# A change to a kernel

A Trainium2 kernel in raw Bass. Each change is traced through the code before it is run; then its result is given, and at the end why.

## The inputs

From the reference program:

~~~python
kernel_name = 'mk_sandwich_d2_jaxref_r4_fe0d1c'
~~~

The reference program's inputs, by name, type and shape:

~~~text
L0_attn_X: float32 [8, 512, 256]
L0_attn_Wq: float32 [512, 256]
L0_attn_Wk: float32 [512, 256]
L0_attn_Wv: float32 [512, 256]
L0_attn_Wo: float32 [256, 512]
L0_attn_lq1: float32 [16, 16]
L0_attn_lk1: float32 [16, 16]
L0_attn_lq2: float32 [16, 16]
L0_attn_lk2: float32 [16, 16]
L0_attn_rms_scale: float32 [32]
L0_ffn_wqkv: float32 [2, 256, 1536]
L0_ffn_q_scale: float32 [2, 64]
L0_ffn_k_scale: float32 [2, 64]
L0_ffn_wo: float32 [2, 512, 256]
L0_ffn_ln_g: float32 [2, 256]
L0_ffn_ln_b: float32 [2, 256]
L0_ffn_w1: float32 [2, 256, 1364]
L0_ffn_b1: float32 [2, 1364]
L0_ffn_w2: float32 [2, 682, 256]
L0_ffn_b2: float32 [2, 256]
L1_attn_Wqk_t: float32 [256, 256]
L1_attn_Wv_t: float32 [256, 256]
L1_attn_Wo_t: float32 [256, 256]
L1_attn_tau_t: float32 [16, 1, 1]
L1_attn_Wqk_c: float32 [256, 256]
L1_attn_Wv_c: float32 [256, 256]
L1_attn_Wo_c: float32 [256, 256]
L1_attn_tau_c: float32 [8, 1, 1]
L1_attn_ln1_w: float32 [256]
L1_attn_ln1_b: float32 [256]
L1_attn_ln2_w: float32 [256]
L1_attn_ln2_b: float32 [256]
L1_attn_gamma1: float32 [256]
L1_attn_gamma2: float32 [256]
L1_ffn_gate_w: float32 [256, 8]
L1_ffn_w1: float32 [8, 256, 512]
L1_ffn_b1: float32 [8, 512]
L1_ffn_ln1_g: float32 [8, 512]
L1_ffn_ln1_b: float32 [8, 512]
L1_ffn_w2: float32 [8, 512, 256]
L1_ffn_b2: float32 [8, 256]
L1_ffn_ln_g: float32 [256]
L1_ffn_ln_b: float32 [256]
~~~

## The kernel

This version passes the check below. Parts that the changes do not touch are left out, as marked.

~~~python
import concourse.bass as bass
from concourse import mybir
from contextlib import ExitStack
fp32 = mybir.dt.float32
fp32r = mybir.dt.float32r
bf16 = mybir.dt.bfloat16
ALU = mybir.AluOpType
ACT = mybir.ActivationFunctionType
AX = mybir.AxisListType
B, N, D = 8, 512, 256
P = 128
NT = N // P
KD = D // P
EPS = 1e-5
class Stage:
# ... lines 16 to 20 left out
    def sb(self, name, shape, dt=fp32):
        return self.ctx.enter_context(self.nc.sbuf_tensor(self.name + name, shape, dt, side=self.side))
# ... lines 23 to 30 left out
        self.sem = nc.alloc_semaphore(name=name)
        ctx.semaphores.append(self.sem)
        self.per_batch = per_batch
    def at(self, b, k):
        b, ahead = b if isinstance(b, tuple) else (b, 0)
        return b * self.per_batch + (ahead * self.per_batch + k)
# ... lines 37 to 52 left out
        last = nc.vector.bn_stats(stats[:, t, :], src)
    link(last, standing=passed)
    for t in range(len(srcs)):
        last = nc.vector.bn_aggr(mv[:, t, :], stats[:, t, :])
    return last
class InverseRoots:
# ... lines 59 to 65 left out
    def step(self, pool, b, k, out, src, eps, neg_half):
        standing_wait(pool, self.given.sem, self.given.at(b, k + 1), self.passed.sem)
        self.nc.gpsimd.tensor_scalar(out, src, eps, None, ALU.add).then_inc(self.added.sem, 1)
        pool.wait_ge(self.added.sem, self.added.at(b, k + 1))
        self.nc.gpsimd.tensor_tensor(out, out, neg_half, ALU.pow).then_inc(self.ready.sem, 1)
    def wait(self, eng, b, k):
        eng.wait_ge(self.ready.sem, self.ready.at(b, k + 1))
def normalise(nc, dst, src, mv, rstd, t):
    return nc.vector.tensor_scalar(dst, src, mv[:, t, 0:1], rstd[:, t:t + 1], ALU.subtract, ALU.mult)
def column(vec, p=P):
    return vec.rearrange("(n p) -> p n", p=p)
def differential_attention(nc, side, ident, x_dram, out_dram, normed_dram, wq, wk, wv, wo, lam_vecs, rms_scale, con):
    H, DH, M = 16, 16, 2
# ... lines 79 to 84 left out
    TILES = J * 2 * M
# ... lines 86 to 89 left out
    SETS = 3
# ... lines 91 to 112 left out
    sb, signal, ctx = own.sb, own.flag, own.ctx
    def run(following):
# ... lines 115 to 162 left out
        stored, normed_stored = signal("stored", 16), signal("normed_stored", 16)
# ... lines 164 to 192 left out
        def batches(eng, before, body, drain):
# ... lines 194 to 198 left out
            drain(B)
# ... lines 200 to 210 left out
        def _(sp):
# ... lines 212 to 219 left out
            def pack(b, hd):
                slot, j, r = hd % SLOTS, hd // HJ, DH * (hd % HJ)
                for n, pair in enumerate((slice(0, 3, 2), slice(0, 4, 3), slice(1, 3, 1), slice(1, 4, 2))):
                    sp.dma_start(packed_qk[DH * n:DH * (n + 1), :, slot, :, :].bitcast(fp32),
                                 halves[r:r + DH, pair, j, :, :].bitcast(fp32)).then_inc(packed[slot].sem, 16)
# ... lines 225 to 235 left out
            def store(b):
                sp.wait_ge(y_ready.sem, y_ready.at(b, 1))
                sp.dma_start(out_v[b], x_res[:, :, :]).then_inc(stored.sem, 16)
                standing_wait(sp, stored.sem, stored.at(b, 16), passed.sem)
# ... lines 240 to 261 left out
            def drain(b):
                sp.wait_ge(normed_stored.sem, normed_stored.at(b, 0))
                following.ahead_sync(sp)
                store(b - 1)
                store_normed(b - 1)
                sp.wait_ge(normed_stored.sem, normed_stored.at(b, 16))
            batches(sp, before, body, drain)
        @block.gpsimd
        def _(pool):
# ... lines 271 to 295 left out
            def add_residual(b):
                standing_wait(pool, res_loaded.sem, res_loaded.at(b, 16), passed_pool.sem)
                standing_wait(pool, y_normed.sem, y_normed.at(b, 1), passed_pool.sem)
                nc.gpsimd.tensor_tensor(x_res[:, :, :], x_res[:, :, :], y[:, :, :], ALU.add).then_inc(y_ready.sem, 1)
# ... lines 300 to 585 left out
        def _(dve):
# ... lines 587 to 618 left out
            def combine(b, hd, live):
# ... lines 620 to 622 left out
                sums = ps_misc[:, :].rearrange("p (t m d) -> p t m d", t=NT, m=M)
                nc.vector.reciprocal(inv[:, :, :], sums[:, :, :, HV]).then_inc(combined.sem, 1)
# ... lines 625 to 634 left out
                nc.vector.tensor_tensor(o_head, o_head, o_tmp[:, :, :], ALU.add).then_inc(o_ready.sem, 1)
            def sum_squares(b, j):
                dve.wait_ge(osq_ready.sem, osq_ready.at(b, j + 1))
                nc.vector.tensor_reduce(of_group(oss, j), osq[:, :, :].rearrange("p t (h d) -> p t h d", d=HV), AX.X,
                                        ALU.add).then_inc(roots_o.given.sem, 1)
            def norm_heads(b, j):
                roots_o.wait(dve, b, j)
# ... lines 642 to 663 left out
            def norm_output(b, t):
                if t == 0:
                    roots_y.wait(dve, b, 0)
# ... lines 667 to 669 left out
            def add_last(b):
                dve.wait_ge(res_loaded.sem, res_loaded.at(b, 16))
                dve.wait_ge(y_normed.sem, y_normed.at(b, 1))
                nc.vector.tensor_tensor(x_res[:, :, :], x_res[:, :, :], y[:, :, :], ALU.add).then_inc(y_ready.sem, 1)
            def norm_last(b):
                roots_sum.wait(dve, b, 0)
# ... lines 676 to 720 left out
            def set_up():
# ... lines 722 to 728 left out
                nc.vector.tensor_reduce(lam_s[:, :, :], lam_pr.rearrange("p n (h d) -> p n h d", d=DH),
                                        AX.X, ALU.add).then_inc(setup_order.sem, 1)
# ... lines 731 to 739 left out
            def before():
                for t in range(NT):
                    input_stats(0, t)
                roots_in.wait(dve, 0, 0)
# ... lines 744 to 758 left out
def window_attention(nc, side, ident, x_dram, out_dram, layer, w, con):
# ... lines 760 to 765 left out
    BLOCKS = 2 * NT - 1
# ... lines 767 to 772 left out
    SETS = 4
# ... lines 774 to 783 left out
    sb, signal, ctx = own.sb, own.flag, own.ctx
# ... lines 785 to 804 left out
    def run(following):
# ... lines 806 to 823 left out
        sums, inv = sb("sums", [P, SETS, 4]), sb("inv", [P, SETS, 4])
# ... lines 825 to 830 left out
        res_loaded, stored = signal("res_loaded", 16), signal("stored", 16)
# ... lines 832 to 849 left out
        def batches(eng, before, body, drain):
# ... lines 851 to 855 left out
            drain(B)
        block = ctx.enter_context(nc.Block())
        @block.sync
        def _(sp):
# ... lines 860 to 872 left out
            def store(after):
                b = after - 1
                standing_wait(sp, y_ready.sem, y_ready.at(after, 0), passed.sem)
                sp.dma_start(out_v[b], out_sb[:, :, :]).then_inc(stored.sem, 16)
# ... lines 877 to 883 left out
            sp.sem_inc(stored.sem, 16)
# ... lines 885 to 892 left out
            sp.wait_ge(stored.sem, 16 * B)
# ... lines 894 to 933 left out
        def _(pe):
# ... lines 935 to 1078 left out
            def drain(b):
                for s in range(4):
                    step(b, s, (-1,))
            batches(pe, before, body, drain)
        @block.scalar
        def _(act):
# ... lines 1085 to 1116 left out
            def evacuate_probs(b, s, r):
# ... lines 1118 to 1120 left out
                lo, blocks = (0, 3) if s % 2 == 0 else (3, 4)
                nc.scalar.copy(probsT[:, r, lo * P:(lo + blocks) * P], ps_x[:, 0:blocks * P]).then_inc(probsT_ready.sem, 1)
# ... lines 1123 to 1164 left out
            def drain(b):
                for s in range(4):
                    step(b, s, (-1,))
            batches(act, before, body, drain)
        @block.vector
        def _(dve):
# ... lines 1171 to 1178 left out
            def rotate(b, n, first):
# ... lines 1180 to 1194 left out
                nc.vector.tensor_reduce(ss[:, n, :], sq[:, n % 2, :].rearrange("p (h d) -> p h d", d=DH), AX.X,
                                        ALU.add).then_inc(ss_ready.sem, 1)
# ... lines 1197 to 1203 left out
            def add_residual(after, half):
                b = ref(after, -1)
                dve.wait_ge(y_psum.sem, y_psum.at(b, half + 1))
                if half == 0:
                    dve.wait_ge(res_loaded.sem, res_loaded.at(b, 16))
                    dve.wait_ge(stored.sem, stored.at(after, 0))
# ... lines 1210 to 1225 left out
            def invert(b, s):
                dve.wait_ge(probs_ready.sem, probs_ready.at(b, s + 1))
                nc.vector.reciprocal(inv[:, s % SETS, :], sums[:, s % SETS, :]).then_inc(inv_ready.sem, 1)
# ... lines 1229 to 1247 left out
            def drain(b):
                step(b, 0, (-1,))
                following.ahead_vector(dve)
                for s in range(1, 4):
                    step(b, s, (-1,))
            batches(dve, before, body, drain)
# ... lines 1254 to 1256 left out
def gated_ffn(nc, side, ident, y_dram, x_dram, out_dram, layer, w, con, cleared=None):
# ... lines 1258 to 1264 left out
    sb, signal, ctx = own.sb, own.flag, own.ctx
# ... lines 1266 to 1268 left out
    out_sb, yn = sb("out", [P, NT, D]), sb("yn", [P, NT, D])
# ... lines 1270 to 1282 left out
    loaded, stored = signal("loaded", 3 * 16), signal("stored", 16)
# ... lines 1284 to 1300 left out
    for lo, n, at in ((0, 0, 0), (HID, 1, G_AT)):
# ... lines 1302 to 1338 left out
    def norm_input(dve, b):
        roots_in.wait(dve, b, 0)
# ... lines 1341 to 1347 left out
    def run(following):
        ps_a = [ctx.enter_context(nc.psum_tensor(f"f{layer}_ps_a{i}", [P, N], fp32)) for i in range(2)]
        ps_g = [ctx.enter_context(nc.psum_tensor(f"f{layer}_ps_g{i}", [P, N], fp32)) for i in range(2)]
        ps_t = [ctx.enter_context(nc.psum_tensor(f"f{layer}_ps_t{i}", [P, N], fp32)) for i in range(2)]
        ps_y = ctx.enter_context(nc.psum_tensor(f"f{layer}_ps_y", [P, NT, D], fp32))
        block = ctx.enter_context(nc.Block())
        @block.sync
        def _(sp):
            def store(b):
# ... lines 1357 to 1360 left out
                sp.dma_start(out_v[b], out_sb[:, :, :]).then_inc(stored.sem, 16)
                sp.wait_ge(stored.sem, stored.at(b, 16))
# ... lines 1363 to 1391 left out
        def _(pool):
            def norm_output(b):
                roots.step(pool, b, 0, rstd_y[:, :], mv_y[:, :, 1], EPS, neg_half[:, :])
                pool.wait_ge(roots.ready.sem, roots.ready.at(b, 1))
                if b >= 1:
                    pool.wait_ge(stored.sem, stored.at(b - 1, 16))
# ... lines 1398 to 1403 left out
                nc.gpsimd.tensor_tensor(out_sb[:, :, :], out_sb[:, :, :], x_res[:, :, :], ALU.add).then_inc(y_ready.sem, 1)
# ... lines 1405 to 1420 left out
        def _(pe):
            pe.wait_ge(weights_in.sem, 16 * len(loads))
            def turn_input(b):
                pe.wait_ge(hn_ready.sem, hn_ready.at(b, 1))
                for k in range(KD):
                    for t in range(NT):
                        last = nc.tensor.transpose(ps_t[k][:, t * P:(t + 1) * P], hn[:, t, k * P:(k + 1) * P],
                                                   ident[:, :])
                    last.then_inc(hT_psum.sem, 1)
            def hidden(b, c):
# ... lines 1431 to 1440 left out
                for ps, lo, done in ((ps_g, HID, g_psum), (ps_a, 0, a_psum)):
                    for k in range(KD):
                        last = nc.tensor.matmul(ps[c % 2][:, :], w1[:, k, lo + c * P:lo + (c + 1) * P], hT[:, k, :],
# ... lines 1444 to 1446 left out
            for b in range(B):
# ... lines 1448 to 1454 left out
                for c in range(CK):
                    m = part(c)
                    pe.wait_ge(gated_ready.sem, gated_ready.at(b, c + 1))
                    for t in range(NT):
                        last = nc.tensor.matmul(ps_y[:, t, :], gated[0:m, c, t * P:(t + 1) * P], w2[0:m, c, :],
# ... lines 1460 to 1462 left out
        def _(act):
            act.wait_ge(weights_in.sem, 16 * len(loads))
            def evacuate_hT(b):
                if b >= 1:
                    act.wait_ge(a_psum.sem, a_psum.at(b - 1, CK))
                for k in range(KD):
                    act.wait_ge(hT_psum.sem, hT_psum.at(b, k + 1))
                    nc.scalar.activation(hT[:, k, :], ps_t[k][:, :], ACT.Identity, bias=ln[:, 1, k:k + 1],
# ... lines 1471 to 1491 left out
        def _(dve):
            dve.wait_ge(weights_in.sem, 16 * len(loads))
            def output_stats(b):
                row_stats(nc, Order(dve, out_order, b), [yn[:, t, :] for t in range(NT)], stats_y, mv_y,
                          roots.passed_dve.sem).then_inc(roots.given.sem, 1)
            def multiply(b, c):
# ... lines 1498 to 1502 left out
                nc.vector.scalar_tensor_tensor(gated[0:m, c, :], ps_a[c % 2][0:m, :], b1[0:m, 0, c:c + 1],
                                               gelu[0:m, c % 2, :], ALU.add, ALU.mult).then_inc(gated_ready.sem, 1)
            def add_output(b):
                dve.wait_ge(y_psum.sem, y_psum.at(b, 1))
                dve.wait_ge(biased.sem, biased.at(b, 1))
                if LAST:
                    if b >= 1:
                        dve.wait_ge(normed.sem, normed.at(b - 1, 1))
                    nc.vector.tensor_tensor(yn[:, :, :], y_res[:, :, :], ps_y[:, :, :], ALU.add).then_inc(y_taken.sem, 1)
                    dve.wait_ge(y_taken.sem, y_taken.at(b, 1))
                else:
                    if b >= 1:
                        dve.wait_ge(stored.sem, stored.at(b - 1, 16))
                    out = following.handed if b == B - 1 else out_sb
                    nc.vector.tensor_tensor(out[:, :, :], y_res[:, :, :], ps_y[:, :, :], ALU.add).then_inc(y_ready.sem, 1)
                    dve.wait_ge(y_ready.sem, y_ready.at(b, 1))
                    dve.sem_inc(y_taken.sem, 1)
            for b in range(B):
                for c in range(CK):
# ... lines 1522 to 1528 left out
                    if c == 4:
                        dve.wait_ge(y_res_in.sem, y_res_in.at(b, 16))
                        nc.vector.tensor_tensor(y_res[:, :, :], y_res[:, :, :],
                                                b2[:, :].unsqueeze(1).to_broadcast([P, NT, D]), ALU.add)\
# ... lines 1533 to 1536 left out
            def norm_last(b):
                roots.wait(dve, b, 0)
                out = following.handed
                for t in range(NT):
                    last = normalise(nc, out[:, t, :], yn[:, t, :], mv_y, rstd_y, t)
# ... lines 1542 to 1544 left out
                nc.vector.tensor_tensor(out[:, :, :], out[:, :, :], x_res[:, :, :], ALU.add).then_inc(y_ready.sem, 1)
# ... lines 1546 to 1551 left out
def diffusion_attention(nc, side, ident, x_dram, out_dram, w, con):
# ... lines 1553 to 1614 left out
    sb, signal, ctx = own.sb, own.flag, own.ctx
# ... lines 1616 to 1670 left out
    def norm_in(pool, b):
# ... lines 1672 to 1678 left out
        nc.gpsimd.tensor_scalar(var_in[:, :], var_in[:, :], EPS, None, ALU.add).then_inc(in_order.sem, 1)
# ... lines 1680 to 1712 left out
        last = nc.vector.bn_stats(stats_in[:, t, :], x_in[:, t, :])
# ... lines 1714 to 1733 left out
    def run(following):
# ... lines 1735 to 1764 left out
        res_loaded, stored = signal("res_loaded", 16), signal("stored", 16)
# ... lines 1766 to 1790 left out
        def batches(eng, before, body, drain):
# ... lines 1792 to 1796 left out
            drain(B)
# ... lines 1798 to 1801 left out
        def _(sp):
            def pack(b, j, prior):
# ... lines 1804 to 1806 left out
                for r in range(HG):
                    hd, at = HG * j + r, ROWS * r
                    for n, pair in enumerate((slice(0, 3, 2), slice(1, 3, 1))):
                        sp.dma_start(packed_qk[ROWS * n:ROWS * (n + 1), :, hd, :].bitcast(fp32),
                                     halves[at:at + ROWS, pair, j % 2, :].bitcast(fp32)).then_inc(packed[hd].sem, 16)
# ... lines 1812 to 1818 left out
            def store(b):
                standing_wait(sp, y_ready.sem, y_ready.at(b, 1), passed.sem)
                sp.dma_start(out_v[b], x_res[:, :, :]).then_inc(stored.sem, 16)
                standing_wait(sp, stored.sem, stored.at(b, 16), passed.sem)
# ... lines 1823 to 1865 left out
        def _(pool):
# ... lines 1867 to 1882 left out
            def norm_output(b):
# ... lines 1884 to 1890 left out
                nc.gpsimd.tensor_tensor(x_res[:, :, :], x_res[:, :, :], y[:, :, :], ALU.add).then_inc(y_ready.sem, 1)
# ... lines 1892 to 1910 left out
            def drain(b):
                following.early_scatter(pool, 0, 0, 2 * NT)
                following.early_root(pool, 2)
                following.early_scatter(pool, 1, 0, 5)
                root_between(b - 1)
                following.ahead_root(pool)
                following.early_scatter(pool, 1, 5, 2 * NT)
                following.early_scatter(pool, 2, 0, 2 * NT)
                roots.step(pool, b - 1, 1, rstd[:, :], mv[:, :, 1], EPS, neg_half[:, :])
                standing_wait(pool, roots.ready.sem, roots.ready.at(b - 1, 2), passed_pool.sem)
            batches(pool, lambda: None, lambda b, live: turn_last(b) if X in live else body(b, live), drain)
# ... lines 1922 to 2273 left out
        def _(dve):
# ... lines 2275 to 2333 left out
            def add_outputs(b, half, kind, psum, added):
# ... lines 2335 to 2337 left out
                nc.vector.tensor_tensor(h[:, 2 * half:2 * half + 2, :], h[:, 2 * half:2 * half + 2, :],
                                        bank(kind, half)[:, :].rearrange("p (t d) -> p t d", d=D), ALU.add)\
# ... lines 2340 to 2350 left out
            def norm_between(b, prior):
                roots.wait(dve, b, 0)
                if prior:
                    dve.wait_ge(hT2_psum.sem, hT2_psum.at(ref(b, -1), KD))
                for t in range(NT):
                    last = normalise(nc, hn2[:, t, :], h[:, t, :], mv, rstd, t)
# ... lines 2357 to 2366 left out
            def channel_logits(b):
                dve.wait_ge(norms_psum.sem, norms_psum.at(b, 1))
                nc.vector.tensor_tensor(logits[:, :, :], logits[:, :, :],
                                        bank("d", 0)[:, 0:KD * P].rearrange("p (k d) -> p k d", k=KD),
                                        ALU.add).then_inc(norms_read.sem, 1)
                dve.wait_ge(norms_read.sem, norms_read.at(b, 1))
                for c in range(KD):
                    last = nc.vector.scalar_tensor_tensor(logits[:, c, :], logits[:, c, :], tau_c[:, c:c + 1],
                                                          block_mask[:, :], ALU.mult, ALU.add)
# ... lines 2376 to 2453 left out
            def norm_last(b):
                roots.wait(dve, b, 1)
                for t in range(NT):
                    last = normalise(nc, y[:, t, :], h[:, t, :], mv, rstd, t)
                last.then_inc(y_normed.sem, 1)
                dve.wait_ge(y_normed.sem, y_normed.at(b, 1))
                nc.vector.tensor_tensor(following.handed[:, :, :], x_res[:, :, :], y[:, :, :], ALU.add).then_inc(y_ready.sem, 1)
            def drain(b):
                for s in range(STEPS):
                    step(b, s, (-1, Y))
                norm_last(b - 1)
            batches(dve, before, body, drain)
# ... lines 2466 to 2469 left out
def expert_mixture(nc, side, ident, x_dram, out_dram, sorted_dram, mixed_dram, w, con):
    E, H = 8, 512
    KH = H // P
    TILES = B * NT
    ROWS = B * N
    BLOCKS = 2 * TILES + E - 1
    SPARE = E * ROWS
    HOLD = 4
    EARLY = 3
    own = Stage(nc, "d_", side)
    sb, signal, ctx = own.sb, own.flag, own.ctx
# ... lines 2481 to 2490 left out
    block_starts, numbers, up_to = sb("block_starts", [P, TILES]), sb("numbers", [P, BLOCKS]), sb("up_to", [P, E, E])
# ... lines 2492 to 2494 left out
    place, pair = sb("place", [P, B, 2 * NT], mybir.dt.uint32), sb("pair", [P, B, 2, NT])
# ... lines 2496 to 2516 left out
    tiles = lambda b: slice(b * NT, (b + 1) * NT)
# ... lines 2518 to 2544 left out
    def norm_input(dve, b):
        roots_in.wait(dve, turn_of(b), 0)
        for t in range(NT):
            last = normalise(nc, h[b][:, t, 1:D + 1], x[b][:, t, :], mv_in, rstd_in, t)
# ... lines 2549 to 2563 left out
        last = nc.vector.bn_stats(early_stats[:, t, :], lent_x[c % 2][:, t, :])
# ... lines 2565 to 2572 left out
    def early_norm(dve, c, half):
        if half == 0:
# ... lines 2575 to 2577 left out
            early_roots.wait(dve, c, 0)
            nc.vector.tensor_copy(lent_h[c][:, :, 0], goals[:, tiles(c)])
        for t in (2 * half, 2 * half + 1):
            last = normalise(nc, lent_h[c][:, t, 1:D + 1], lent_x[c % 2][:, t, :], early_mv[:, c, :, :],
# ... lines 2582 to 2602 left out
    def early_select(dve, c, scores):
# ... lines 2604 to 2613 left out
        nc.vector.tensor_tensor(pair[:, c, 1, :], early_best[:, :, 1], early_best[:, :, 0], ALU.subtract)\
# ... lines 2615 to 2629 left out
        for t in range(NT):
            nc.vector.tensor_tensor(counts[:, c * NT + t + 1, :], counts[:, c * NT + t, :], early_chosen[:, t, :], ALU.add)\
              .then_inc(early_counted.sem, 1)
            dve.wait_ge(early_counted.sem, early_counted.at(c, t + 1))
    def early_exponential(act, c):
        act.wait_ge(early_given.sem, early_given.at(c, 1))
        nc.scalar.activation(pair[:, c, 1, :], pair[:, c, 1, :], ACT.Exp).then_inc(early_exp.sem, 1)
# ... lines 2637 to 2642 left out
    def early_places(dve, c, ranks):
        dve.wait_ge(early_ranked.sem, early_ranked.at(c, 1))
        nc.vector.tensor_tensor(early_slots[:, :, :], ranks[:, 0:NT * E].rearrange("p (t e) -> p t e", e=E),
                                regions[:, :].unsqueeze(1).to_broadcast([P, NT, E]), ALU.add).then_inc(early_rank_read.sem, 1)
        dve.wait_ge(early_exp.sem, early_exp.at(c, 1))
        nc.vector.tensor_scalar(pair[:, c, 0, :], pair[:, c, 1, :], 1.0, None, ALU.add).then_inc(early_slot.sem, 1)
# ... lines 2649 to 2653 left out
        nc.vector.tensor_reduce(early_place[:, :], early_picked[:, :, :, :].rearrange("p k t e -> p (k t) e"), AX.X, ALU.add)\
          .then_inc(early_slot.sem, 1)
        nc.vector.reciprocal(pair[:, c, 0, :], pair[:, c, 0, :]).then_inc(early_slot.sem, 1)
        dve.wait_ge(early_slot.sem, early_slot.at(c, 5))
        nc.vector.tensor_copy(place[:, c, :], early_place[:, :]).then_inc(early_placed.sem, 1)
        nc.vector.tensor_tensor(pair[:, c, 1, :], pair[:, c, 1, :], pair[:, c, 0, :], ALU.mult).then_inc(early_paired.sem, 1)
# ... lines 2660 to 2668 left out
    def run(following):
# ... lines 2670 to 2683 left out
        done = sb("done", [P, BLOCKS, E])
        expert_f, behind = sb("expert_f", [P, BLOCKS]), sb("behind", [1, BLOCKS])
        row_f = sb("row_f", [1, BLOCKS])
        plan_f, plan = sb("plan_f", [1, 2, BLOCKS]), sb("plan", [1, 2, BLOCKS], mybir.dt.int32)
# ... lines 2688 to 2697 left out
        got = sb("got", [P, 3, NT, 2, D])
        yn, last_norm = sb("yn", [P, 2, NT, D]), sb("last_norm", [P, 2, NT, D])
        ln_g, ln_b = sb("ln_g", [P, D]), sb("ln_b", [P, D])
        stats_out, mv_out, rstd_out = (sb("stats_out", [P, 2, NT, 6]), sb("mv_out", [P, NT, 2]), sb("rstd_out", [P, NT]))
        mv_sum, rstd_sum = sb("mv_sum", [P, 2, NT, 2]), sb("rstd_sum", [P, 2, NT])
        neg_mean, shift = sb("neg_mean", [P, NT]), sb("shift", [P, NT])
        ps_z, ps_t, ps_h, ps_y = ([ctx.enter_context(nc.psum_tensor(f"d_ps_{name}{i}", [P, H], fp32)) for i in range(2)]
# ... lines 2705 to 2716 left out
        rows_in, w1_in, w2_in, y_stored = ([signal(f"{name}{i}", 16) for i in range(HOLD)]
                                           for name in ("rows_in", "w1_in", "w2_in", "y_stored"))
        rT_psum, rT_ready = signal("rT_psum"), signal("rT_ready")
        z_psum, z_read, z_linked = signal("z_psum"), signal("z_read"), signal("z_linked")
        roots = InverseRoots(ctx, nc, "d_roots", 1)
        zn_ready, znT_psum, g_ready = signal("zn_ready"), signal("znT_psum"), signal("g_ready")
# ... lines 2723 to 2734 stand in the diff
        block = ctx.enter_context(nc.Block())
        @block.sync
        def _(sp):
            for b in range(EARLY + 1, B - 1):
                sp.dma_start(x[b][:, :, :], x_v[b]).then_inc(x_loaded[b].sem, 16)
            for dst, src in biases:
# ... lines 2741 to 2767 left out
            for s in range(BLOCKS + 2):
                if HOLD <= s < BLOCKS:
                    load_first(s)
                if s < BLOCKS:
                    load_rows(s)
                if 0 <= s - 2 < BLOCKS:
                    load_second(s - 2)
# ... lines 2775 to 2787 stand in the diff
                load_results(b)
            for i in range(2):
                sp.wait_ge(stored[i].sem, stored[i].at(B // 2, 0))
        @block.gpsimd
        def _(pool):
# ... lines 2793 to 2799 left out
            def find_goals(j):
# ... lines 2801 to 2803 left out
                to = slice(j % GOALS, j % GOALS + 1)
                nc.gpsimd.tensor_scalar(goal_f[:, to], rows[:, j % HOLD, D + 1:D + 2], expert_f[:, j:j + 1],
                                        rows[:, j % HOLD, 0:1], ALU.is_equal, ALU.add).then_inc(goal_added.sem, 1)
                pool.wait_ge(goal_added.sem, goal_added.at(j, 1))
                if j >= GOALS:
                    pool.wait_ge(y_stored[j % HOLD].sem, y_stored[j % HOLD].at(j // HOLD - 1, 0))
# ... lines 2810 to 2812 left out
            def send(j):
                pool.wait_ge(y_ready.sem, y_ready.at(j, 1))
                pool.wait_ge(goal_ready.sem, goal_ready.at(j, 1))
                if j >= HOLD:
                    pool.wait_ge(y_stored[j % HOLD].sem, y_stored[j % HOLD].at(j // HOLD, 0))
                nc.gpsimd.indirect_dma_start(
                    mixed_dram[:, :], bass.IndirectOffsetOnAxis(ap=goal[:, j % GOALS:j % GOALS + 1], axis=0),
                    y[:, j % HOLD, :], None).then_inc(y_stored[j % HOLD].sem, 16)
# ... lines 2821 to 2830 left out
            for j in range(2):
                find_goals(j)
            for s in range(BLOCKS + 3):
                if s < BLOCKS:
                    roots.step(pool, s, 0, rstd[:, s % 2, :], mv[:, s % 2, 1:2], EPS, neg_half[:, 0:1])
                if 0 <= s - 3:
# ... lines 2837 to 2848 stand in the diff
                nc.gpsimd.tensor_tensor(shift[:, :], neg_mean[:, :], rstd_out[:, :], ALU.mult).then_inc(shifted.sem, 1)
            def add_input(b):
                pool.wait_ge(out_normed.sem, out_normed.at(b, 1))
                nc.gpsimd.tensor_tensor(last_norm[:, b % 2, :, :], last_norm[:, b % 2, :, :], x[b][:, :, :], ALU.add)\
                  .then_inc(out_ready.sem, 1)
            for s in range(B + 2):
                if s < B:
# ... lines 2856 to 2862 stand in the diff
            pe.wait_ge(gates_in.sem, 16 * len(gates))
            def turn_input(b):
                n = turn_of(b)
                pe.wait_ge(h_ready.sem, h_ready.at(n, 1))
                for k in range(KD):
                    if n >= 2:
                        pe.wait_ge(hT_ready.sem, hT_ready.at(n - 2, k + 1))
                    for t in range(NT):
                        last = nc.tensor.transpose((ps_z, ps_t)[n % 2][k][:, t * P:(t + 1) * P],
                                                   h[b][:, t, 1 + k * P:1 + (k + 1) * P], ident[:, :])
                    last.then_inc(hT_psum.sem, 1)
            def weigh_gates(b):
# ... lines 2875 to 2878 left out
                for t in range(NT):
                    for k in range(KD):
                        last = nc.tensor.matmul(ps_y[n % 2][:, t * E:(t + 1) * E], hT[:, n % 2, k, t * P:(t + 1) * P],
                                                gate_w[:, k, :], start=k == 0, stop=k == KD - 1)
                last.then_inc(gates_psum.sem, 1)
            def rank(b):
# ... lines 2885 to 2888 left out
                nc.tensor.matmul(ps_h[n % 2][:, 0:NT * E], before_me[:, :],
                                 chosen[:, n % 2, :, :].rearrange("p t e -> p (t e)"), start=True, stop=False)
                nc.tensor.matmul(ps_h[n % 2][:, 0:NT * E], ones[:, :],
# ... lines 2892 to 2899 left out
            nc.tensor.matmul(ps_t[0][:, 0:E], ones[:, :], counts[:, TILES, :], start=True, stop=True)\
              .then_inc(total_psum.sem, 1)
            def turn_rows(j):
# ... lines 2903 to 2907 left out
                for k in range(KD):
                    last = nc.tensor.transpose(ps_h[j % 2][:, k * P:(k + 1) * P], rows[:, j % HOLD, 1 + k * P:1 + (k + 1) * P],
                                               ident[:, :])
                last.then_inc(rT_psum.sem, 1)
            def hidden(j):
# ... lines 2913 to 2916 left out
                for k in range(KD):
                    last = nc.tensor.matmul(ps_z[j % 2][:, :], rT[:, j % 2, k, :], w1[:, j % HOLD, k * H:(k + 1) * H],
                                            start=k == 0, stop=k == KD - 1)
                last.then_inc(z_psum.sem, 1)
            def turn_hidden(j):
# ... lines 2922 to 2926 left out
                for c in range(KH):
                    last = nc.tensor.transpose(ps_t[j % 2][:, c * P:(c + 1) * P], zn[:, j % 2, c * P:(c + 1) * P],
                                               ident[:, :])
                last.then_inc(znT_psum.sem, 1)
            def output(j):
# ... lines 2932 to 2934 left out
                for c in range(KH):
                    last = nc.tensor.matmul(ps_y[j % 2][:, 0:D], gT[:, j % 2, c, :], w2[:, j % HOLD, c * D:(c + 1) * D],
# ... lines 2937 to 2939 left out
            for s in range(BLOCKS + 3):
                if s + 1 < BLOCKS:
                    turn_rows(s + 1)
                if s < BLOCKS:
                    hidden(s)
                if 0 <= s - 2 < BLOCKS:
                    turn_hidden(s - 2)
# ... lines 2947 to 2953 stand in the diff
                if b < EARLY:
# ... lines 2955 to 2966 stand in the diff
            def evacuate_hT(b):
                n = turn_of(b)
                if n >= 2:
                    act.wait_ge(gates_psum.sem, gates_psum.at(n - 2, 1))
                for k in range(KD):
                    act.wait_ge(hT_psum.sem, hT_psum.at(n, k + 1))
                    nc.scalar.copy(hT[:, n % 2, k, :], (ps_z, ps_t)[n % 2][k][:, :]).then_inc(hT_ready.sem, 1)
            def weigh_pair(b):
                act.wait_ge(pair_ready.sem, pair_ready.at(turn_of(b), 1))
                nc.scalar.activation(pair[:, b, 1, :], pair[:, b, 1, :], ACT.Exp).then_inc(exp_ready.sem, 1)
# ... lines 2977 to 2981 left out
            def evacuate_rows(j):
# ... lines 2983 to 2985 left out
                nc.scalar.copy(rT[:, j % 2, :, :].rearrange("p k n -> p (k n)"), ps_h[j % 2][:, 0:KD * P])\
                  .then_inc(rT_ready.sem, 1)
            def activate(j):
# ... lines 2989 to 2992 left out
                for c in range(KH):
                    gain, bias = (w2[:, j % HOLD, KH * D + n * KH + c:KH * D + n * KH + c + 1] for n in range(2))
                    last = nc.scalar.activation(gT[:, j % 2, c, :], ps_t[j % 2][:, c * P:(c + 1) * P], ACT.Gelu,
# ... lines 2996 to 2998 left out
            for s in range(BLOCKS + 2):
                if s + 1 < BLOCKS:
                    evacuate_rows(s + 1)
                if 0 <= s - 2 < BLOCKS:
                    activate(s - 2)
            def weigh(b, k):
                act.wait_ge(got_in[b % 3].sem, got_in[b % 3].at(b // 3 + 1, 0))
                for t in range(NT):
                    last = nc.scalar.activation(got[:, b % 3, t, k, :], got[:, b % 3, t, k, :], ACT.Identity,
                                                scale=pair[:, b, k, t:t + 1])
                last.then_inc(weighted.sem, 1)
            def norm_output(b):
                act.wait_ge(shifted.sem, shifted.at(b, 1))
                act.wait_ge(out_scaled.sem, out_scaled.at(b, 1))
                if b >= 2:
                    act.wait_ge(stored[b % 2].sem, stored[b % 2].at(b // 2, 0))
                for t in range(NT):
                    last = nc.scalar.activation(last_norm[:, b % 2, t, :], yn[:, b % 2, t, :], ACT.Identity,
                                                bias=shift[:, t:t + 1], scale=rstd_out[:, t:t + 1])
                last.then_inc(out_normed.sem, 1)
# ... lines 3019 to 3030 stand in the diff
        @block.vector
        def _(dve):
            dve.wait_ge(gates_in.sem, 16 * len(gates))
            def select(b):
                n = turn_of(b)
                link = Order(dve, select_order, n)
                dve.wait_ge(gates_psum.sem, gates_psum.at(n, 1))
                nc.vector.tensor_copy(logits[:, :, :].rearrange("p t e -> p (t e)"), ps_y[n % 2][:, 0:NT * E])\
# ... lines 3039 to 3045 left out
                nc.vector.tensor_tensor(pair[:, b, 1, :], best[:, :, 1], best[:, :, 0], ALU.subtract)\
# ... lines 3047 to 3059 left out
                for t in range(NT):
                    at = (EARLY + n) * NT + t
                    nc.vector.tensor_tensor(counts[:, at + 1, :], counts[:, at, :], chosen[:, n % 2, t, :],
                                            ALU.add).then_inc(counted.sem, 1)
                    dve.wait_ge(counted.sem, counted.at(n, t + 1))
                link.close()
            def find_places(b):
                n = turn_of(b)
                dve.wait_ge(rank_psum.sem, rank_psum.at(n, 1))
                nc.vector.tensor_tensor(slots[:, :, :], ps_h[n % 2][:, 0:NT * E].rearrange("p (t e) -> p t e", e=E),
                                        regions[:, :].unsqueeze(1).to_broadcast([P, NT, E]), ALU.add)\
                  .then_inc(rank_read.sem, 1)
                dve.wait_ge(exp_ready.sem, exp_ready.at(n, 1))
                nc.vector.tensor_scalar(pair[:, b, 0, :], pair[:, b, 1, :], 1.0, None, ALU.add).then_inc(slot_order.sem, 1)
# ... lines 3074 to 3078 left out
                nc.vector.reciprocal(pair[:, b, 0, :], pair[:, b, 0, :]).then_inc(slot_order.sem, 1)
                nc.vector.tensor_reduce(place_f[:, b, :], picked[:, :, :, :].rearrange("p k t e -> p (k t) e"), AX.X, ALU.add)\
# ... lines 3081 to 3083 left out
                nc.vector.tensor_tensor(pair[:, b, 1, :], pair[:, b, 1, :], pair[:, b, 0, :], ALU.mult)\
# ... lines 3085 to 3105 left out
            link(nc.vector.tensor_copy(total[:, :], ps_t[0][:, 0:E]))
            link(nc.vector.tensor_tensor(over[:, :, :], total[:, :].unsqueeze(2).to_broadcast([P, E, TILES]),
                                         block_starts[:, :].unsqueeze(1).to_broadcast([P, E, TILES]), ALU.is_gt))
            link(nc.vector.tensor_reduce(blocks[:, :], over[:, :, :], AX.X, ALU.add))
            link(nc.vector.tensor_tensor(summed[:, :, :], up_to[:, :, :], blocks[:, :].unsqueeze(1).to_broadcast([P, E, E]),
                                         ALU.mult))
            link(nc.vector.tensor_reduce(ends[:, :], summed[:, :, :], AX.X, ALU.add))
            link(nc.vector.tensor_tensor(done[:, :, :], numbers[:, :].unsqueeze(2).to_broadcast([P, BLOCKS, E]),
                                         ends[:, :].unsqueeze(1).to_broadcast([P, BLOCKS, E]), ALU.is_ge))
            link(nc.vector.tensor_reduce(expert_f[:, :], done[:, :, :], AX.X, ALU.add))
            link(nc.vector.tensor_tensor(done[0:1, :, :], done[0:1, :, :],
                                         blocks[0:1, :].unsqueeze(1).to_broadcast([1, BLOCKS, E]), ALU.mult))
            link(nc.vector.tensor_reduce(behind[:, :], done[0:1, :, :], AX.X, ALU.add))
# ... lines 3119 to 3121 left out
            link(nc.vector.scalar_tensor_tensor(row_f[:, :], expert_f[0:1, :], float(ROWS), row_f[:, :], ALU.mult, ALU.add))
# ... lines 3123 to 3127 left out
            def take_hidden(j):
                e = dve.value_load(plan[0:1, 0, j:j + 1], min_val=0, max_val=E - 1)
                dve.wait_ge(z_psum.sem, z_psum.at(j, 1))
                nc.vector.tensor_tensor(z[:, j % 2, :], ps_z[j % 2][:, :], b1[:, bass.ds(e * H, H)], ALU.add)\
# ... lines 3132 to 3136 left out
            def normalise_hidden(j):
                roots.wait(dve, j, 0)
# ... lines 3139 to 3143 left out
            def take_output(j):
                e = dve.value_load(plan[0:1, 0, j:j + 1], min_val=0, max_val=E - 1)
                dve.wait_ge(y_psum.sem, y_psum.at(j, 1))
                if j >= HOLD:
                    dve.wait_ge(y_stored[j % HOLD].sem, y_stored[j % HOLD].at(j // HOLD, 0))
                nc.vector.tensor_tensor(y[:, j % HOLD, :], ps_y[j % 2][:, 0:D], b2[:, bass.ds(e * D, D)], ALU.add)\
                  .then_inc(y_ready.sem, 1)
            def norm_again(b, t):
                if t == 0:
                    dve.wait_ge(x_again.sem, x_again.at(b, 16))
                last = normalise(nc, h[b][:, t, 1:D + 1], x[b][:, t, :], early_mv[:, b, :, :], early_rstd[:, b, :], t)
                if t == NT - 1:
                    last.then_inc(h_again.sem, 1)
            for s in range(BLOCKS + 4):
                if s < BLOCKS:
                    take_hidden(s)
                if 0 <= s - 1 < BLOCKS:
                    normalise_hidden(s - 1)
                if 0 <= s - 3 < BLOCKS:
# ... lines 3163 to 3170 stand in the diff
                    last = nc.vector.bn_stats(stats_out[:, 0, t, :], sums(b, t))
                last.then_inc(sum_linked.sem, 1)
                dve.wait_ge(sum_linked.sem, sum_linked.at(b, 1))
                for t in range(NT):
                    last = nc.vector.bn_aggr(mv_sum[:, b % 2, t, :], stats_out[:, 0, t, :])
                last.then_inc(roots_sum.given.sem, 1)
            def scale_output(b):
                roots_sum.wait(dve, b, 0)
                if b >= 2:
                    dve.wait_ge(out_normed.sem, out_normed.at(b - 2, 1))
                for t in range(NT):
                    last = nc.vector.scalar_tensor_tensor(yn[:, b % 2, t, :], sums(b, t), mv_sum[:, b % 2, t, 0:1], ln_g[:, :],
# ... lines 3183 to 3185 left out
                for t in range(NT):
                    last = nc.vector.scalar_tensor_tensor(yn[:, b % 2, t, :], yn[:, b % 2, t, :], rstd_sum[:, b % 2, t:t + 1],
                                                          ln_b[:, :], ALU.mult, ALU.add)
                last.then_inc(out_scaled.sem, 1)
                dve.wait_ge(out_scaled.sem, out_scaled.at(b, 1))
            def output_stats(b):
                for t in range(NT):
                    last = nc.vector.bn_stats(stats_out[:, 1, t, :], yn[:, b % 2, t, :])
                last.then_inc(out_linked.sem, 1)
                dve.wait_ge(out_linked.sem, out_linked.at(b, 1))
                if b >= 1:
                    dve.wait_ge(shifted.sem, shifted.at(b - 1, 1))
# ... lines 3198 to 3209 stand in the diff
    own.lend, own.early_load, own.early_statistics, own.early_root, own.early_norm = (lend, early_load, early_statistics,
                                                                                      early_root, early_norm)
    own.early_turn, own.early_copy, own.early_weigh, own.early_select = early_turn, early_copy, early_weigh, early_select
    own.early_exponential, own.early_rank, own.early_places = early_exponential, early_rank, early_places
    own.early_scatter, own.early_landed = early_scatter, early_landed
    own.early_copied, own.early_read, own.early_rank_read = early_copied, early_read, early_rank_read
    return own
def build(nc, a, con, out):
# ... lines 3218 to 3223 left out
    mixed = nc.dram_tensor("mixed_dram", (4 * P + 2 * B * N, D), fp32).ap()
# ... lines 3225 to 3254 left out
    before, own = np.where(k < q, low, 0.0), np.where(k > q, low, 0.0)
# ... lines 3256 to 3279 left out
def kernel(**inputs):
# ... lines 3281 to 3306 left out
    return r.results[0]["out_0_dram"]
~~~

## The check

Each version is built for the chip and then run in the instruction-level simulator with its race detector on. The run must end, and the outputs must be finite and agree with the reference within bounds. A version can fail by a data race, a semaphore race, a deadlock, NaN or inf, wrong values, a read of memory that it has not written, or a refusal by the build. The simulator fills memory that was never written with NaN and refuses most reads of bytes that still belong to an earlier tile.

## Change 1, to the kernel above

~~~diff
--- before.py
+++ after.py
@@ -2723,12 +2723,13 @@
         y_psum, y_ready = signal("y_psum"), signal("y_ready")
         goal_added, goal_ready = signal("goal_added"), signal("goal_ready")
         got_in, weighted, sum_psum = [signal(f"got_in{i}", 16) for i in range(3)], signal("weighted", 2), signal("sum_psum")
+        first_half, first_added = signal("first_half", 16), signal("first_added", 2)
         sum_linked, out_linked, scaled_once, out_scaled = signal("sum_linked"), signal("out_linked"), signal("scaled_once"), signal("out_scaled")
         roots_sum, roots_out = InverseRoots(ctx, nc, "d_roots_sum", 1), InverseRoots(ctx, nc, "d_roots_out", 1)
         mean_taken, shifted, out_normed, out_ready = (signal("mean_taken"), signal("shifted"), signal("out_normed"),
                                                       signal("out_ready"))
         stored = [signal(f"stored{i}", 16) for i in range(2)]
-        sums = lambda b, t: (ps_z, ps_t, ps_h, ps_y)[b % 4][t // 2][:, t % 2 * D:(t % 2 + 1) * D]
+        sums = lambda b, t: h[0][:, t, 1:D + 1] if b == 0 else (ps_z, ps_t, ps_h, ps_y)[b % 4][t // 2][:, t % 2 * D:(t % 2 + 1) * D]
         biases = [(b1[:, :], w["b1"].rearrange("e h -> (e h)").partition_broadcast(P)),
                   (b2[:, :], w["b2"].rearrange("e d -> (e d)").partition_broadcast(P)),
                   (ln_g[:, :], w["ln_g"].partition_broadcast(P)), (ln_b[:, :], w["ln_b"].partition_broadcast(P))]
@@ -2775,13 +2776,16 @@
                 if s % 16 == 8 and s // 16 < EARLY:
                     load_again(s // 16)
             def load_results(b):
-                if b >= 3:
-                    sp.wait_ge(sum_psum.sem, sum_psum.at(b - 3, 1))
+                if b == 3:
+                    sp.wait_ge(first_added.sem, 2)
+                elif b > 3:
+                    sp.wait_ge(sum_psum.sem, sum_psum.at(b - 4, 1))
                 elif b == 1:
                     sp.wait_ge(got_in[0].sem, got_in[0].at(1, 0))
                 lo = HOLD * P + 2 * b * N
-                sp.dma_start(got[:, b % 3, :, :, :], mixed_dram[lo:lo + 2 * N, :].rearrange("(t p k) d -> p t k d", p=P, k=2))\
-                  .then_inc(got_in[b % 3].sem, 16)
+                results = mixed_dram[lo:lo + 2 * N, :].rearrange("(t p k) d -> p t k d", p=P, k=2)
+                parts = slice(0, NT // 2) if b == 0 else slice(0, NT)
+                sp.dma_start(got[:, b % 3, parts, :, :], results[:, parts, :, :]).then_inc(got_in[b % 3].sem, 16)
             for i in range(HOLD):
                 sp.wait_ge(y_stored[i].sem, y_stored[i].at((BLOCKS - 1 - i) // HOLD, 16))
             for b in range(B):
@@ -2837,12 +2841,15 @@
                     send(s - 3)
                 if s + 2 < BLOCKS:
                     find_goals(s + 2)
+            nc.gpsimd.drain()
             def root_of_sum(b):
                 roots_sum.step(pool, b, 0, rstd_sum[:, b % 2, :], mv_sum[:, b % 2, :, 1], EPS, neg_half[:, :])
             def root_of_output(b):
                 if b >= 1:
                     pool.wait_ge(out_normed.sem, out_normed.at(b - 1, 1))
                 roots_out.step(pool, b, 0, rstd_out[:, :], mv_out[:, :, 1], EPS, neg_half[:, :])
+                if b == B - 1:
+                    return
                 nc.gpsimd.tensor_scalar(neg_mean[:, :], mv_out[:, :, 0], -1.0, None, ALU.mult).then_inc(mean_taken.sem, 1)
                 pool.wait_ge(mean_taken.sem, mean_taken.at(b, 1))
                 pool.wait_ge(roots_out.ready.sem, roots_out.ready.at(b, 1))
@@ -2856,7 +2863,7 @@
                     root_of_sum(s)
                 if 0 <= s - 1 < B:
                     root_of_output(s - 1)
-                if s >= 2:
+                if 0 <= s - 2 < B - 1:
                     add_input(s - 2)
         @block.tensor
         def _(pe):
@@ -2947,7 +2954,7 @@
                 if 0 <= s - 3 < BLOCKS:
                     output(s - 3)
             def sum_results(b):
-                if b >= 4:
+                if b >= 5:
                     pe.wait_ge(scaled_once.sem, scaled_once.at(b - 4, 1))
                 elif b == 3:
                     pe.wait_ge(y_ready.sem, y_ready.at(BLOCKS, 0))
@@ -2955,12 +2962,12 @@
                     pe.wait_ge(h_again.sem, h_again.at(b, 1))
                 for k in range(-1, 2):
                     if k >= 0:
-                        pe.wait_ge(weighted.sem, weighted.at(b, k + 1))
+                        pe.wait_ge(weighted.sem, weighted.at(b - 1, k + 1))
                     for t in range(NT):
                         last = nc.tensor.matmul(sums(b, t), ident[:, :], h[b][:, t, 1:D + 1] if k < 0 else got[:, b % 3, t, k, :],
                                                 start=k < 0 and t % 2 == 0, stop=k == 1 and t % 2 == 1)
                 last.then_inc(sum_psum.sem, 1)
-            for b in range(B):
+            for b in range(1, B):
                 sum_results(b)
         @block.scalar
         def _(act):
@@ -3019,12 +3026,17 @@
             def store(b):
                 act.wait_ge(out_ready.sem, out_ready.at(b, 1))
                 act.dma_start(out_v[b], last_norm[:, b % 2, :, :]).then_inc(stored[b % 2].sem, 16)
+            for i in range(HOLD):
+                act.wait_ge(y_stored[i].sem, y_stored[i].at((BLOCKS - 1 - i) // HOLD, 16))
+            act.dma_start(got[:, 0, NT // 2:NT, :, :],
+                          mixed_dram[HOLD * P:HOLD * P + 2 * N, :].rearrange("(t p k) d -> p t k d", p=P, k=2)[:, NT // 2:NT, :, :])\
+               .then_inc(first_half.sem, 16)
             act.wait_ge(paired.sem, paired.at(LATE, 0))
             for s in range(B + 4):
-                if s < B:
+                if 0 < s < B:
                     weigh(s, 0)
                     weigh(s, 1)
-                if 0 <= s - 3 < B:
+                if 0 <= s - 3 < B - 1:
                     norm_output(s - 3)
                 if s >= 4:
                     store(s - 4)
@@ -3163,8 +3175,19 @@
                     take_output(s - 3)
                 if 0 <= s // 16 - 1 < EARLY and s % 16 < NT:
                     norm_again(s // 16 - 1, s % 16)
+            def add_first():
+                dve.wait_ge(got_in[0].sem, got_in[0].at(0, 16))
+                for k in range(2):
+                    for t in range(NT):
+                        if k == 0 and t == NT // 2:
+                            dve.wait_ge(first_half.sem, 16)
+                        last = nc.vector.scalar_tensor_tensor(h[0][:, t, 1:D + 1], got[:, 0, t, k, :], pair[:, 0, k, t:t + 1],
+                                                              h[0][:, t, 1:D + 1], ALU.mult, ALU.add)
+                    last.then_inc(first_added.sem, 1)
+                    dve.wait_ge(first_added.sem, k + 1)
             def sum_stats(b):
-                dve.wait_ge(sum_psum.sem, sum_psum.at(b, 1))
+                if b:
+                    dve.wait_ge(sum_psum.sem, sum_psum.at(b - 1, 1))
                 if b >= 1:
                     dve.wait_ge(roots_sum.ready.sem, roots_sum.ready.at(b - 1, 1))
                 for t in range(NT):
@@ -3198,12 +3221,23 @@
                 for t in range(NT):
                     last = nc.vector.bn_aggr(mv_out[:, t, :], stats_out[:, 1, t, :])
                 last.then_inc(roots_out.given.sem, 1)
+            def finish_last(b):
+                roots_out.wait(dve, b, 0)
+                dve.wait_ge(stored[b % 2].sem, stored[b % 2].at(b // 2, 0))
+                for t in range(NT):
+                    last = normalise(nc, last_norm[:, b % 2, t, :], yn[:, b % 2, t, :], mv_out, rstd_out, t)
+                last.then_inc(out_normed.sem, 1)
+                dve.wait_ge(out_normed.sem, out_normed.at(b, 1))
+                nc.vector.tensor_tensor(last_norm[:, b % 2, :, :], last_norm[:, b % 2, :, :], x[b][:, :, :], ALU.add)\
+                  .then_inc(out_ready.sem, 1)
+            add_first()
             for s in range(B + 1):
                 if s < B:
                     sum_stats(s)
                 if s >= 1:
                     scale_output(s - 1)
                     output_stats(s - 1)
+            finish_last(B - 1)
         own.close()
     own.ahead_sync, own.ahead_load, own.ahead_fill, own.ahead_root, own.run = ahead_sync, ahead_load, ahead_fill, ahead_root, run
     own.ahead_stats, own.ahead_norm = (lambda dve: input_stats(dve, EARLY)), (lambda dve: norm_input(dve, EARLY))
~~~

### Trace

1. The hunks in order.
 - Signals: `first_half` (16) and `first_added` (2) are new; `sums(0, t)` becomes `h[0][:, t, 1:D + 1]`.
 - `load_results`: new waits, and batch 0 loads only t = 0..1 of `got[:, 0]`.
 - Pool: a `drain()`; `root_of_output(7)` returns early; `add_input` runs for b = 0..6.
 - PE: `sum_results` runs for b = 1..7, with shifted `weighted` indices and the `scaled_once` wait from b = 5.
 - ACT: `y_stored` waits, a half load of `got[:, 0]`, `weigh` for 1..7, `norm_output` for 0..6.
 - DVE: `add_first`, a shifted `sum_psum` wait, and `finish_last(7)`, which increments `out_normed` and `out_ready`.

2. Half loads of `got[:, 0]`. BLOCKS = 2·32 + 7 = 71 and HOLD = 4. Slots 0..2 get 18 sends, 288; slot 3 gets 17, 272. ACT waits for `at((70 - i) // 4, 16)`, which is 17·16 + 16 = 288 for i = 0..2 and 272 for i = 3. All scattered rows have therefore landed, by the full-count rule of the Trainium skill's page "DMA: Bandwidth & Descriptors". The halves, t 0..1 from SP and t 2..3 from ACT, are disjoint, and each has its own semaphore. ACT's wait stands after its activation loop, so the sends it waits for need nothing that ACT issues later.

3. `add_first`. Is `h[0]` complete when DVE reads it? `norm_again(0, t)` writes it on DVE at s = 16..19. `got_in[0] >= 16` depends on SP's `y_stored` waits, which depend on sends that waited for `y_ready` increments, the last of them made by DVE at s = 73. These come after the norms in a FIFO engine, so the chain returns to DVE. The scalar `pair[:, 0, k, t:t + 1]` is [P, 1], last written in `early_places`, long before that chain. Round k = 1 reads `h[0]` after `dve.wait_ge(first_added.sem, 1)`; the statistics follow `>= 2`. In each round t = 0..3 touch different columns. The t = 2 and 3 reads follow `first_half >= 16`. The arithmetic is got·pair + h, the same sum that PE formed.

4. Reuse of `got`. The batch 3 load waits for `first_added >= 2`, so both rounds have read slot 0 and both halves have landed. Batch 4 waits `sum_psum.at(0, 1)` = 1, which is now the sum of batch 1; batch 7 waits `at(3, 1)` = 4, the sum of batch 4. Each is the slot's previous user. ACT's `weigh(3)` waits `got_in[0] >= 32`, and only batches 0 and 3 have incremented it by then. DVE's `>= 16` cannot be met by the batch 3 load, which waits for DVE.

5. `weighted` and `sum_psum`. `weigh(1, 0)` makes `weighted` 1; PE's wait for b = 1, k = 0 is `at(0, 1)` = 1. For b = 7, k = 1 it is `at(6, 2)` = 14, equal to seven batches of two. `sum_stats(7)` waits `at(6, 1)` = 7, also right.

6. PSUM. Batch 4 is now the first sum in `ps_z` and has no wait of its own for that bank. Could `take_hidden(70)` still be reading it? PE's `output(70)` needs ACT's activation of block 70. That needs the transpose of its normalised hidden rows, which DVE makes after `take_hidden(70)`. The printed function names show this chain; some wait lines in it are left out. Batch 4 also follows batch 3's `y_ready` wait for 71, which DVE increments later than that read. Batch 5 reuses `ps_t` from batch 1 and waits `scaled_once.at(1, 1)` = 2: scales of batches 0 and 1. `scale_output(0)` still runs; the line that increments `scaled_once` is left out.

7. Tail on Pool and ACT. `shifted` is incremented for 0..6, and the last waiter, `output_stats(7)`, needs `at(6, 1)` = 7. `norm_output` ends at b = 6, so `out_normed` is raised seven times by ACT and the eighth time by DVE. Can the eighth stand in for the seventh? `root_of_output(7)` first waits `out_normed.at(6, 1)` = 7, and DVE's `finish_last` waits for that root. So ACT's seventh increment precedes DVE's. This one closes.

8. `out_ready` now has two sources as well. Pool's `add_input(b)` raises it for b = 0..6; DVE's last `tensor_tensor` raises it for b = 7. ACT's `store(6)` waits `out_ready.at(6, 1)` = 7 and `store(7)` waits 8. Does anything put Pool's seventh increment before DVE's? In Pool's loop, trip s = 8 issues no `root_of_sum`, then `root_of_output(7)`, then `add_input(6)`. The root comes first. DVE is released by `roots_out.wait(dve, 7, 0)`, which counts the `pow`, an instruction ahead of `add_input(6)` on Pool.

9. The other waits of `finish_last(7)` are tested in turn. `stored[1].at(3, 0)` = 48 is met by batches 1, 3 and 5; batch 6 uses `stored[0]`. `out_normed.at(7, 1)` = 8 is DVE's own increment on top of ACT's seven. None of them depends on `add_input(6)` or `store(6)`. After the root, Pool adds 1024 elements per partition while DVE runs four 256-element normalises and one 1024-element add, with no edge between them.

10. Consequence. With `out_ready` at 6, either increment makes it 7. If DVE's arrives first, `store(6)` sends `last_norm[:, 0]` while Pool is still adding `x[6]` to it. Even if Pool usually wins, the wait for 7 can be met by different increments. The buffers of the two final adds differ (slot 0 and slot 1), so the adds themselves do not clash; the semaphore count is what fails. In the earlier version only Pool incremented `out_ready`, and its FIFO order kept the count meaningful.

11. Remaining places. `finish_last` reads `mv_out` and `rstd_out` after the root's semaphore, and `yn[:, 1]` from `scale_output(7)`, whose end waits `out_scaled`. Its add follows `out_normed >= 8`. `last_norm[:, 1]` is free once store 5 has landed. All new compute operands are SBUF fp32 shapes with matching partitions. `drain()` on Pool adds only a completion point. No waiting cycle shows: ACT's `weigh(4)` needs load 4, which needs only sum 1.

12. Weighing. Counts, buffer reuse, arithmetic and deadlock checks close. The one fault is the unordered pair of `out_ready` increments from Pool (batch 6) and DVE (batch 7) against ACT's wait for 7. It is a property of the ordering, so a detector should see it on any schedule; the data race on `last_norm[:, 0]` follows only if DVE wins. The forecast is a semaphore race.

Verdict before the run: it fails with a semaphore race (chance of passing: 6 in 100).

### Result

The version failed with a semaphore race.

~~~text
SemaphoreRace: DVE (I-40202) increments semaphore 214:d_out_ready from 7 to 8 and is not ordered after Activation (I-36533)'s wait for it >= 7, which can be met by Pool (I-33943) (incremented it to 7) and also by this update: on hardware the wait may pass after either.
~~~

## Trying a fix

Step 8 found it. DVE I-40202, the last add of `finish_last(7)`, raises `d_out_ready` 7 to 8; Activation I-36533, the wait in `store(6)`, needs 7, and Pool I-33943, `add_input(6)`, supplies it. DVE must wait for Pool's seventh increment before its own add.

~~~diff
--- before.py
+++ after.py
@@ -3229,4 +3229,5 @@
                 last.then_inc(out_normed.sem, 1)
                 dve.wait_ge(out_normed.sem, out_normed.at(b, 1))
+                dve.wait_ge(out_ready.sem, out_ready.at(b - 1, 1))
                 nc.vector.tensor_tensor(last_norm[:, b % 2, :, :], last_norm[:, b % 2, :, :], x[b][:, :, :], ALU.add)\
                   .then_inc(out_ready.sem, 1)
~~~

DVE's wait for `out_ready.at(6, 1)` = 7 puts its increment after all seven of Pool's, the ones that `store(6)` counts. No cycle appears: `add_input(6)` needs only `out_normed >= 7`, which Pool already passed before root 7. `store(7)` still waits for 8. The remaining risk is a fault in the last store or in the left-out closing code that the first message hid; the `stored` counts still reach 64. Chance of passing: 92 in 100.

The patched version passed the check.

The run confirms that with DVE's wait for 7 the check no longer finds a fault; the patched version was not run on a chip. The patch cures the fault, since DVE's eighth increment now follows Pool's seventh. It gives up the overlap of DVE's last add with `add_input(6)`, two adds on different slots of `last_norm`; the four normalises may still overlap. Another cure would keep that overlap: DVE's last add raises a semaphore of its own, and `store(7)` waits for that one instead of for `out_ready` at 8.

## Why change 1 failed

For a wait for at least a count, an increment that the wait did not count is safe when it is ordered after the wait, or after the increments that the wait counted. It races when it is ordered after neither and the wait can also be met by it in place of a counted one. The message gives the first half of this rule; the passing run bears out the second.

In the starting kernel Pool alone raised `out_ready`, once for each batch, and its queue order kept each count tied to its batch.

A chip could be harmed: if DVE came first, `store(6)` could send `last_norm[:, 0]` before Pool had finished adding `x[6]` (not run).

The trace in hindsight. The forecast before the first run was right. Steps 8 and 9 decided it, and both hold.

Step 11 is false where it says load 4 "needs only sum 1". SP first has to pass load 3's `sp.wait_ge(first_added.sem, 2)`, so both rounds of `add_first` are needed as well. Those rounds wait only for the two half loads and DVE's own increments, so no cycle follows.

Step 6 rested partly on left-out wait lines, as it said. The early store in step 10 was not seen, since Pool made 7 in the run; the patched version has no such path.

To carry over. When the last trip of a loop moves to another engine but keeps the loop's counting semaphore, check that the new engine's increment is ordered after every wait for a lower count, or after the increments which that wait counts. A shared input, such as the root here, does not order it behind the old engine's later work.
